# A change to a kernel

A Trainium2 kernel in raw Bass. Each change is traced through the code before it is run; then its result is given, and at the end why.

## The inputs

The reference program's inputs, by name, type and shape:

~~~text
x: float32 [12500, 128]
src: int32 [200000]
dst: int32 [200000]
edge_attr_128: float32 [200000, 128]
L0_gnn_W0: float32 [256, 128]
L0_gnn_b0: float32 [128]
L0_gnn_W1: float32 [256, 128]
L0_gnn_b1: float32 [128]
L0_gnn_W2: float32 [256, 128]
L0_gnn_b2: float32 [128]
L1_gnn_ln1_g: float32 [128]
L1_gnn_ln1_b: float32 [128]
L1_gnn_W: float32 [128, 128]
L1_gnn_att_src: float32 [4, 32]
L1_gnn_att_dst: float32 [4, 32]
L1_gnn_gat_b: float32 [128]
L1_gnn_ln2_g: float32 [128]
L1_gnn_ln2_b: float32 [128]
L1_gnn_w1: float32 [128, 256]
L1_gnn_b1: float32 [256]
L1_gnn_w2: float32 [256, 128]
L1_gnn_b2: float32 [128]
L2_gnn_eps: float32 []
L2_gnn_W1: float32 [128, 256]
L2_gnn_g1: float32 [256]
L2_gnn_b1: float32 [256]
L2_gnn_W2: float32 [256, 128]
L2_gnn_g2: float32 [128]
L2_gnn_b2: float32 [128]
~~~

## The kernel

This version passes the check below. Parts that the changes do not touch are left out, as marked.

~~~python
from contextlib import ExitStack, contextmanager
import concourse.bass as bass
from concourse import mybir
F32 = mybir.dt.float32
I32 = mybir.dt.int32
ALU = mybir.AluOpType
ACT = mybir.ActivationFunctionType
AX_X = mybir.AxisListType.X
N = 12500
E = 200000
D = 128
P = 128
CH = 500
# ... lines 14 to 16 left out
TILE = 128
HALF = 16
GT = 8
GPH = HALF // GT
NHALF = 98
NIT = NHALF // 2
NTILE = NHALF * HALF
NGRP = NTILE // GT
EP = NTILE * TILE
GE = GT * TILE
W = 80
H = 4
C = D // H
XW = D + 2 * H
EPS = 1e-5
FAR = 1e30
GT4 = 4
W4 = 64
NGRP4 = NTILE // GT4
REG = 12800
# ... lines 37 to 43 stand in the diff
        with ExitStack() as self.stage_ctx:
            yield
            sems, self.stage_sems = self.stage_sems, []
            with self.nc.Block() as block:
                @block.sync
                def _(sp):
                    for x in sems:
                        sp.sem_clear(x)
    def sem(self, name):
        x = self.stage_ctx.enter_context(self.nc.semaphore(name))
        self.stage_sems.append(x)
        return x
    def pool_sem(self):
        return self.pool_sems.pop()
    def sb(self, name, shape, dt=F32):
        return self.ctx.enter_context(self.nc.sbuf_tensor(name, shape, dt))
    def hbm(self, name, shape, dt=F32):
        return self.nc.dram_tensor(name, shape, dt, kind="Internal").ap()
    def col(self, t, c):
        return t[:, bass.ds(c * CH, CH)]
    def bank(self, first, c, n=CH):
        return self.psum[:, bass.ds((c % 2) * 512 + first * 512, n)]
def allocate(net):
    net.A = net.sb("regionA", [P, REG])
    net.B = net.sb("regionB", [P, REG])
    net.C = net.sb("regionC", [P, NSUB * XW])
    net.work = net.sb("work", [P, 2 * HALF * XW])
    net.onehot = net.sb("onehot", [P, 2, HALF, W])
    net.src_n = net.sb("src_n", [P, NTILE + 4 * HALF])
    net.rel_n = net.sb("rel_n", [P, NTILE + 2 * HALF])
    net.index = net.sb("index", [P, 2, 2 * HALF], I32)
    net.base = net.sb("base", [1, NGRP4], I32)
    net.base_now = net.sb("base_now", [1, NGRP4], I32)
    net.rounds = net.sb("rounds", [1, 2], I32)
    net.offset = net.sb("offset", [P, 1])
    net.due = net.sb("due", [1, NIT + 1], I32)
    net.window0 = net.sb("window0", [P, W])
    net.window = net.sb("window", [P, W])
    net.ident = net.sb("ident", [P, P])
    net.mean_w = net.sb("mean_w", [P, P])
    net.ones = net.sb("ones", [P, P])
    net.eps = net.sb("eps", [P, 1])
    net.psum = net.ctx.enter_context(net.nc.psum_tensor("psum", [P, 8 * 512], F32))
    net.wtmp = net.sb("weights", [P, 2 * 2 * D + 4 * D + 24])
    net.small = net.sb("small", [P, 160])
    net.turn = net.sb("turn", [P, CH])
    net.rows = net.sb("rows", [P, 4 * XW])
    net.XT = net.hbm("x_transposed", [D, N])
    net.HT = net.hbm("h_transposed", [D, N])
    net.ES = net.hbm("edge_sum", [D, N])
    net.TA = net.hbm("rows_a", [N, D])
    net.TB = net.hbm("rows_b", [N, D])
    net.XH = net.hbm("attention_rows", [N, XW])
    net.XHT = net.hbm("projected_transposed", [D, N])
    net.DEALT = net.hbm("dealt_lists", [2, P, NTILE])
    net.UNDEALT = net.hbm("undealt_lists", [2, P, NTILE])
    net.DST = net.hbm("dst_padded", [P + EP + GPH * GE])
    net.RELROW = net.hbm("edge_columns", [NHALF, 2, HALF // 2 * TILE])
    net.BASE4 = net.hbm("group_bases_attention", [NGRP4], I32)
    net.FLAG = net.hbm("segment_flags", [NTILE, H, 2, TILE])
    net.CHAIN = net.hbm("tile_chain", [5, NTILE])
    net.BASE = net.hbm("group_bases", [NGRP], I32)
def each_chunk(eng, body, count=NCH):
    with eng.Fori(0, count // 2) as i:
        for k in range(2):
            body(eng.snap(i * 2 + k), k)
    for c in range(count // 2 * 2, count):
        body(c, c % 2)
def each_pair(eng, body):
    with eng.Fori(0, NIT // 2) as j:
        for k in range(2):
            body(eng.snap(j * 2 + k), k)
    body(NIT - 1, 0)
def stage_index(net, i, parity):
    return net.nc.vector.tensor_copy(
        net.index[:, :, :].rearrange("p a t -> p (a t)")[:, bass.ds(parity * 2 * HALF, 2 * HALF)],
        net.src_n[:, bass.ds(i * 2 * HALF, 2 * HALF)])
def slot(net, k, width=CH):
    return net.work[:, k * 512:k * 512 + width]
def rows_bring(net, pool, s, region, ready):
    pool.sem_inc(s["turned"], 2)
    def bring(c, k):
        pool.wait_ge(ready, c + 3)
        pool.wait_ge(s["turned"], c + 1)
        net.nc.gpsimd.tensor_copy(slot(net, k), net.col(region, c)).then_inc(s["brought"], 1)
    each_chunk(pool, bring)
def rows_turn_step(net, pe, s, first):
    def turn(c, k):
        pe.wait_ge(s["brought"], c + 1)
        pe.wait_ge(s["rows"], c + 1)
        for j in range(4):
            t = net.nc.tensor.transpose(
                net.psum[0:SUB, (first + k) * 512 + j * D:(first + k) * 512 + (j + 1) * D],
                net.work[:, k * 512 + j * SUB:k * 512 + (j + 1) * SUB], net.ident[:, :])
        t.then_inc(s["turned"], 1)
    return turn
def rows_copy_step(net, eng, copy, s, first, region):
    def out(c, k):
        eng.wait_ge(s["turned"], c + 3)
        copy(region[0:SUB, bass.ds(c * 4 * D, 4 * D)],
             net.psum[0:SUB, (first + k) * 512:(first + k + 1) * 512]).then_inc(s["rows"], 1)
    return out
def rows_store(net, sp, s, region, table, width=D):
    with sp.Fori(0, NCH) as c:
        sp.wait_ge(s["rows"], c + 3)
        sp.dma_start(table[bass.ds(c * CH, CH), :].rearrange("(t p) f -> p t f", p=SUB),
# ... lines 150 to 152 left out
def staggered(eng, *steps):
    steps = sorted(steps, key=lambda x: -x[0])
    lead, least = steps[0][0], steps[-1][0]
    def turn(t, parity):
        for lag, step in steps:
            if not isinstance(t, int):
                step(eng.snap(t - lag), (parity - lag) % 2)
            elif 0 <= t - lag < NCH:
                step(t - lag, (parity - lag) % 2)
    pairs = (NCH + least - lead) // 2
    for t in range(least, lead):
        turn(t, t)
    with eng.Fori(0, pairs) as i:
        for k in range(2):
            turn(eng.snap(i * 2 + (lead + k)), lead + k)
# ... lines 168 to 181 left out
def inverse_steps_tensor(net, pe, s, used, spread_bank=lambda k: 2 + k):
# ... lines 183 to 191 left out
    def spread(c, k):
        pe.wait_ge(s["inverse"], c + 1)
        pe.wait_ge(used, c + 3 - banks)
        at = spread_bank(k) * 512
# ... lines 196 to 201 left out
def inverse_steps_scalar(net, act, s, centred, tokens=2):
# ... lines 203 to 213 left out
def inverse_steps_vector(net, dve, s, use, spread_bank=lambda k: 2 + k):
# ... lines 215 to 221 left out
def prepare(net):
# ... lines 223 to 247 left out
    before, after, joins, joined_next, single = (mini(k) for k in range(5))
# ... lines 249 to 258 left out
    with nc.Block() as block:
# ... lines 260 to 268 left out
        def _(sp):
            sp.wait_ge(filled, 2)
            for name, to, sem in (("dst", dst_i, loaded_d), ("src", src_i, loaded_s)):
# ... lines 272 to 291 left out
            sp.dma_start(net.base[:, 0:NGRP], net.BASE.rearrange("(a g) -> a g", a=1)).then_inc(loaded_b, 16)
# ... lines 293 to 300 left out
            for a in range(2):
                sp.dma_start(net.RELROW[:, a, :].rearrange("p (q e) -> p q e", e=TILE),
                             rel4_f.rearrange("p (q a e) -> p a q e", a=2, e=TILE)[:, a]).then_inc(wrote, 16)
# ... lines 304 to 310 left out
        def _(dve):
# ... lines 312 to 375 left out
            V.tensor_tensor(joined_next, dt[:, :, TILE - 1], after, ALU.not_equal).then_inc(quick, 1)
# ... lines 377 to 439 left out
def normalise(net, tag, first=False, keep=False, table=None):
    nc = net.nc
    A, B, Cc = net.A, net.B, net.C
# ... lines 443 to 446 left out
    with nc.Block() as block:
        @block.sync
        def _(sp):
# ... lines 450 to 456 left out
            with sp.Fori(0, NCH) as c:
# ... lines 458 to 464 left out
                sp.wait_ge(s["rows"], c + 3)
# ... lines 466 to 520 left out
        def _(act):
            act.sem_inc(s["dev"], 2)
            act.sem_inc(s["rows"], 2)
# ... lines 524 to 533 left out
def due_chunks(net, eng, first, past, body, before=None):
# ... lines 535 to 541 left out
def aggregate(net, tag, table=None, extra=None, follow=None):
    nc = net.nc
    A, Cc = net.A, net.C
    S = 2
    ST, SG = 2 * HALF // S, 2 * GPH // S
    rows = [net.work[:, h * ST * XW:h * ST * XW + ST * D] for h in range(S)]
    rows3 = [r.rearrange("p (t f) -> p t f", f=D) for r in rows]
    piles = [net.C[:, REG + h * SG * W:REG + (h + 1) * SG * W] for h in range(S)]
    onehot = net.onehot[:, :, :, :].rearrange("p a t w -> p (a t) w")
# ... lines 551 to 558 left out
    onehot_ready = name("onehot")
    gathered = [net.pool_sem() for _ in range(S)]
    summed = name("summed")
    added = net.sem(f"{tag}_added")
    cleared, moved = net.sem(f"{tag}_cleared"), net.sem(f"{tag}_moved")
    piled = name("piled") if extra == "count" else onehot_ready
    with nc.Block() as block:
# ... lines 566 to 570 left out
        def _(pool):
            R = pool.value_load(net.rounds[0:1, 0:1], min_val=1, max_val=256)
            with pool.Fori(0, R) as r:
                def gather(i, k):
                    n = pool.snap(r * NIT + i)
                    pool.wait_ge(index_ready, r * staged + i + 1)
                    for h in range(S):
                        pool.wait_ge(summed[h], n * SG + SG)
                        pool.sem_inc(moved, 1)
                        for t in range(ST):
                            pool.indirect_dma_start(
                                rows3[h][:, t, :], None, table,
                                bass.IndirectOffsetOnAxis(ap=net.index[:, k, h * ST + t:h * ST + t + 1], axis=0)
                            ).then_inc(gathered[h], 16)
# ... lines 585 to 590 left out
        def _(pe):
# ... lines 592 to 596 left out
            with pe.Fori(0, R) as r:
                with pe.Fori(0, NIT) as i:
                    n = pe.snap(r * NIT + i)
                    for h in range(S):
                        pe.wait_ge(piled[h], n + 1)
                        pe.wait_ge(gathered[h], n * 16 * ST + 16 * ST)
                        pe.wait_ge(added, n * 2 * GPH + h * SG + SG)
                        for q in range(SG):
                            for k in range(GT):
                                t = q * GT + k
                                last = nc.tensor.matmul(bank_of(h, q, 0),
                                                        rows3[h][:, t, :], onehot[:, h * ST + t, :],
                                                        start=(k == 0), stop=(k == GT - 1))
# ... lines 610 to 613 left out
                    if dense:
                        with pe.If(i < NIT - 1):
# ... lines 616 to 619 left out
        def _(dve):
# ... lines 621 to 626 left out
            nc.vector.tensor_copy(net.base_now[:, 0:NGRP], net.base[:, 0:NGRP]).then_inc(cleared, 1)
            dve.wait_ge(cleared, 1)
            dve.sem_inc(added, 2 * GPH)
# ... lines 630 to 632 left out
            with dve.Fori(0, R) as r:
                def compare(i, h):
                    dve.wait_ge(summed[h], (r * NIT + i) * SG + SG)
                    nc.vector.tensor_tensor(
                        onehot[:, h * ST:(h + 1) * ST, :],
# ... lines 638 to 640 left out
                        ALU.is_equal).then_inc(onehot_ready[h], 1)
                    if extra == "count":
                        dve.wait_ge(onehot_ready[h], r * NIT + i + 1)
                        nc.vector.tensor_reduce(
                            piles[h].rearrange("p (q w) -> p q w", w=W),
                            onehot[:, h * ST:(h + 1) * ST, :].rearrange("p (q k) w -> p q w k", k=GT),
                            AX_X, ALU.add).then_inc(piled[h], 1)
                def add(i, h):
                    n = r * NIT + i
                    for q in range(SG):
                        at = dve.value_load(net.base_now[0:1, bass.ds(i * 2 * GPH + h * SG + q, 1)],
                                            min_val=0, max_val=N)
                        dve.wait_ge(summed[h], n * SG + 2 * SG)
                        dve.wait_ge(added, n * 2 * GPH + 2 * GPH + h * SG + q)
                        if extra:
                            nc.vector.tensor_tensor(Cc[0:high[1], bass.ds(at, W)], Cc[0:high[1], bass.ds(at, W)],
                                                    bank_of(h, q, 1),
                                                    ALU.add)
                        nc.vector.tensor_tensor(A[:, bass.ds(at, W)], A[:, bass.ds(at, W)],
                                                bank_of(h, q, 0), ALU.add
                                                ).then_inc(added, 1)
                def all_added(count):
                    dve.wait_ge(added, count + 2 * GPH)
                    dve.sem_inc(moved, 1)
                for h in range(S):
                    compare(0, h)
                with dve.Fori(0, NIT - 1) as i:
                    following = dve.snap(i + ahead)
                    stage_index(net, following, following % 2).then_inc(index_ready, 1)
                    for h in range(S):
                        add(i, h)
                        if follow and h == S - 1:
                            due_chunks(net, dve, i, i + 1, lambda c: follow.vector(dve, c),
                                       lambda: all_added((r * NIT + i) * 2 * GPH + 2 * GPH))
                        compare(dve.snap(i + 1), h)
# ... lines 676 to 679 left out
                nc.vector.tensor_scalar(window, window, float(W), None, ALU.add)
                nc.vector.tensor_scalar(net.base_now[:, 0:NGRP], net.base_now[:, 0:NGRP], float(W), float(N),
                                        ALU.add, ALU.min).then_inc(cleared, 1)
                dve.wait_ge(cleared, r + 2)
            if follow:
                due_chunks(net, dve, NIT - 1, None, lambda c: follow.vector(dve, c),
                           lambda: all_added(R * (NIT * 2 * GPH)))
def edge_pass(net, table):
# ... lines 688 to 694 stand in the diff
             for h in range(2)] for k in range(2)]
    onehot = [net.onehot[:, h, :, :] for h in range(2)]
    staged = [net.wtmp[0:W, h * 512:(h + 1) * 512] for h in range(2)]
    bank = lambda k: net.psum[:, k * 512:(k + 1) * 512]
# ... lines 699 to 707 stand in the diff
        turn(0, eng.snap(r * NIT), 0)
        with eng.Fori(0, NIT // 2) as j:
            for k in range(2):
                i = eng.snap(j * 2 + (1 + k))
                turn(i, eng.snap(r * NIT + i), 1 - k)
    with nc.Block() as block:
        @block.gpsimd
        def _(pool):
            R = pool.value_load(net.rounds[0:1, 0:1], min_val=1, max_val=256)
            with pool.Fori(0, R) as r:
                pool.wait_ge(cleared, r + 1)
# ... lines 719 to 731 stand in the diff
            sp.dma_start(net.src_n[:, 0:NTILE], net.DEALT[0]).then_inc(lists, 16)
            sp.dma_start(net.rel_n[:, 0:NTILE], net.DEALT[1]).then_inc(lists, 16)
            sp.dma_start(net.base[:, 0:NGRP], net.BASE.rearrange("(a g) -> a g", a=1)).then_inc(lists, 16)
            R = sp.value_load(net.rounds[0:1, 0:1], min_val=1, max_val=256)
# ... lines 736 to 762 stand in the diff
            for h in range(2):
                act.sem_inc(copied[h], 1)
            R = act.value_load(net.rounds[0:1, 0:1], min_val=1, max_val=256)
            with act.Fori(0, R) as r:
# ... lines 767 to 773 stand in the diff
                        S.copy(staged[h], bank(h)[0:W, :]).then_inc(copied[h], 1)
                each(act, r, turn)
        @block.tensor
        def _(pe):
            T = nc.tensor
            for h in range(2):
                pe.sem_inc(packed[h], 1)
                pe.sem_inc(turned[h], 1)
            R = pe.value_load(net.rounds[0:1, 0:1], min_val=1, max_val=256)
            with pe.Fori(0, R) as r:
                pe.wait_ge(cleared, r + 1)
                def turn(i, n, k):
                    for h in range(2):
# ... lines 787 to 792 stand in the diff
                                             onehot[h][:, t, :], both[k][h][:, :, t * D:(t + 1) * D],
                                             start=(t == q * GT), stop=(t == q * GT + GT - 1))
                        m.then_inc(packed[h], 1)
                        pe.wait_ge(copied[h], n + 2)
                        pe.wait_ge(added[h], n + 1)
                        for x in range(2 * GPH):
                            t = T.transpose(bank(2 + h)[:, x * W:(x + 1) * W], staged[h][:, x * D:(x + 1) * D],
                                            net.ident[0:W, 0:W])
                        t.then_inc(turned[h], 1)
                each(pe, r, turn)
# ... lines 803 to 814 stand in the diff
            dve.wait_ge(lists, 48)
            V.tensor_copy(net.base_now[:, 0:NGRP], net.base[:, 0:NGRP]).then_inc(cleared, 1)
            R = dve.value_load(net.rounds[0:1, 0:1], min_val=1, max_val=256)
            with dve.Fori(0, R) as r:
                dve.wait_ge(cleared, r + 1)
                def compare(i, n, h):
                    if n is not None:
                        dve.wait_ge(packed[h], n + 1)
                    V.tensor_tensor(onehot[h], net.rel_n[:, bass.ds(i * 2 * HALF + h * HALF, HALF)].unsqueeze(2)
                                    .broadcast_to([P, HALF, W]),
                                    window.unsqueeze(1).broadcast_to([P, HALF, W]),
                                    ALU.is_equal).then_inc(onehot_ready[h], 1)
                def add(i, n, k, h):
                    _, at = nc.values_load_multi_w_load_instructions(
                        net.base_now[0:1, bass.ds(i * 2 * GPH + h * GPH, GPH)], engines=(mybir.EngineType.DVE,),
                        min_val=0, max_val=N,
                        skip_runtime_bounds_check_because="base_now is kept at N or below where it is written")
                    dve.wait_ge(turned[h], n + 2)
                    dve.wait_ge(added[1 - h], n + (2 if h else 1))
                    for q in range(GPH):
                        if q:
                            dve.wait_ge(sums, n * 6 + h * 3 + 2)
                        for a in range(2):
                            region = A if a == k else Cc
                            done = added[h] if (q, a) == (GPH - 1, 1) else sums
                            V.tensor_tensor(region[:, bass.ds(at[q], W)], region[:, bass.ds(at[q], W)],
                                            bank(2 + h)[:, (2 * q + a) * W:(2 * q + a + 1) * W], ALU.add
# ... lines 842 to 852 stand in the diff
                            compare(i, n, 1)
                        else:
                            compare(i + 1 if first else dve.snap(i + 1), dve.snap(n + 1), 0)
                stage_index(net, 0, 0).then_inc(index_ready, 1)
                compare(0, None, 0)
                each(dve, r, turn)
                n = dve.snap(r * NIT + (NIT - 1))
                for h in range(2):
                    add(NIT - 1, n, 0, h)
                V.tensor_scalar(window, window, float(W), None, ALU.add)
                V.tensor_scalar(net.base_now[:, 0:NGRP], net.base_now[:, 0:NGRP], float(W), float(N),
                                ALU.add, ALU.min).then_inc(cleared, 1)
class Sage:
    dense = True
    def __init__(self, net, tag, weight, bias, table, first=False):
        self.net, self.table, self.first = net, table, first
        self.weight, self.bias = net.dram[weight], net.dram[bias]
# ... lines 870 to 873 left out
        self.h, self.brought, self.turned, self.rows = s("h"), s("brought"), s("turned"), s("rows")
        self.rows_free, self.stored = s("rows_free"), s("stored")
    def sync(self, sp):
        net = self.net
# ... lines 878 to 881 left out
        with sp.Fori(0, NCH) as c:
            store_rows(sp, self, c, self.table, D)
    def vector_begin(self, dve):
        pass
    def vector(self, dve, c):
        net = self.net
        V = net.nc.vector
        if self.first:
# ... lines 890 to 896 left out
        net = self.net
# ... lines 898 to 904 left out
    def scalar(self, act):
        net = self.net
        act.sem_inc(self.brought, 1)
        act.sem_inc(self.turned, 1)
        act.sem_inc(self.rows, 1)
        act.wait_ge(self.weights, 32)
        with act.Fori(0, NCH) as c:
            act.wait_ge(self.product, c + 1)
            act.wait_ge(self.turned, c + 1)
            net.nc.scalar.activation(net.turn[:, :], dense(net, 0), ACT.Relu, bias=self.b)
# ... lines 915 to 917 left out
def dense(net, k, n=CH, high=P):
    return net.psum[0:high, (4 + k) * 512:(4 + k) * 512 + n]
def turn_rows(net, pe, f, c, k=3):
    pe.wait_ge(f.rows, c + 1)
    for j in range(4):
        t = net.nc.tensor.transpose(net.psum[0:SUB, (4 + k) * 512 + j * D:(4 + k) * 512 + (j + 1) * D],
                                    net.turn[:, j * SUB:(j + 1) * SUB], net.ident[:, :])
    t.then_inc(f.turned, 1)
def copy_rows(net, act, f, c, k=3):
    act.wait_ge(f.turned, c + 2)
    act.wait_ge(f.rows_free, c + 1)
    net.nc.scalar.copy(net.rows[0:SUB, 0:4 * D], dense(net, k, 4 * D, SUB)).then_inc(f.rows, 1)
def store_rows(sp, f, c, table, width):
    sp.wait_ge(f.rows, c + 2)
    sp.dma_start(table[bass.ds(c * CH, CH), :].rearrange("(t p) f -> p t f", p=SUB),
                 f.net.rows[0:SUB, 0:4 * width].rearrange("p (t f) -> p t f", f=width)
# ... lines 934 to 936 left out
class Project:
    dense = True
    def __init__(self, net, tag):
        self.net = net
# ... lines 941 to 948 left out
        self.brought, self.turned, self.rows, self.rows_free = s("brought"), s("turned"), s("rows"), s("rows_free")
        self.stored, self.carried, self.kept = s("stored"), s("carried"), s("kept")
        self.ws, self.bs = net.wtmp[:, 0:2 * D], net.small[:, 5:6]
        self.w = net.wtmp[:, 264:264 + XW]
# ... lines 953 to 957 left out
    def sync(self, sp):
        net = self.net
        sp.dma_start(self.ws.rearrange("p (k n) -> p k n", k=2),
                     net.dram["L0_gnn_W2"].rearrange("(k p) n -> p k n", k=2)).then_inc(self.weights, 16)
        sp.dma_start(self.w[:, 0:D], net.dram["L1_gnn_W"]).then_inc(self.weights, 16)
        for to, name in ((self.bs, "L0_gnn_b2"), (self.gain, "L1_gnn_ln1_g"), (self.shift, "L1_gnn_ln1_b")):
            sp.dma_start(to, net.dram[name].rearrange("(p a) -> p a", a=1)).then_inc(self.weights, 16)
        for to, name in ((self.a_s, "L1_gnn_att_src"), (self.a_d, "L1_gnn_att_dst")):
            sp.dma_start(to, net.dram[name].rearrange("h (c a) -> (h c) a", a=1)).then_inc(self.weights, 16)
        sp.sem_inc(self.rows_free, 1)
        with sp.Fori(0, NCH) as c:
            at = sp.snap(c * CH)
            sp.wait_ge(self.average, c + 1)
            sp.dma_start(net.C[:, bass.ds(at, CH)], net.XT[:, bass.ds(at, CH)]).then_inc(self.x_loaded, 16)
            sp.wait_ge(self.x, c + 1)
            sp.sem_inc(self.carried, 1)
            sp.dma_start(net.XT[:, bass.ds(at, CH)], net.B[:, bass.ds(at, CH)]).then_inc(self.x_saved, 16)
            sp.wait_ge(self.h, c + 1)
            sp.dma_start(net.HT[:, bass.ds(at, CH)], net.B[:, bass.ds(at, CH)]).then_inc(self.h_saved, 16)
# ... lines 977 to 979 left out
            sp.dma_start(net.XHT[:, bass.ds(at, CH)], net.A[:, bass.ds(at, CH)]).then_inc(self.kept, 16)
        sp.wait_ge(self.kept, 16 * NCH)
    def vector_begin(self, dve):
        V, net = self.net.nc.vector, self.net
# ... lines 984 to 996 left out
        V.tensor_copy(self.w[:, D:XW], dense(net, 2, 2 * H)).then_inc(self.joined, 1)
    def vector(self, dve, c):
        net = self.net
        V, A, B, Cc = net.nc.vector, net.col(net.A, c), net.col(net.B, c), net.col(net.C, c)
# ... lines 1001 to 1011 left out
        V.scalar_tensor_tensor(out=B, in0=Cc, scalar=0.0, in1=A, op0=ALU.max, op1=ALU.mult).then_inc(self.h, 1)
# ... lines 1013 to 1020 left out
        T, net = self.net.nc.tensor, self.net
# ... lines 1022 to 1028 left out
    def tensor(self, pe, c):
        net = self.net
        T, A, B = net.nc.tensor, net.col(net.A, c), net.col(net.B, c)
        pe.wait_ge(self.average, c + 1)
        pe.wait_ge(self.rows, c + 1)
# ... lines 1034 to 1047 left out
        T.matmul(dense(net, 2, high=2 * H), self.w[:, D:XW], net.turn[:, :], start=True, stop=True
                 ).then_inc(self.turned, 1)
    def scalar(self, act):
        net = self.net
        S = net.nc.scalar
        act.sem_inc(self.turned, 1)
        act.sem_inc(self.rows, 1)
        act.wait_ge(self.weights, 112)
        with act.Fori(0, NCH) as c:
# ... lines 1057 to 1069 left out
            S.activation(net.turn[:, :], net.col(net.A, c), ACT.Identity, bias=self.shift, scale=self.gain).then_inc(self.brought, 1)
# ... lines 1071 to 1077 left out
            S.copy(net.rows[0:SUB, 2 * XW:4 * XW], dense(net, 3, 2 * XW, SUB)).then_inc(self.rows, 1)
def gat_pass(net):
    nc = net.nc
    A, B, Cc, V = net.A, net.B, net.C, net.nc.vector
# ... lines 1082 to 1094 left out
    held = [Cc[:, spare + 384:spare + 384 + XW], net.wtmp[:, 3 * P:3 * P + XW]]
# ... lines 1096 to 1108 left out
    onehot = [x.rearrange("p (t w) -> p t w", w=W4) for x in onehot_flat]
# ... lines 1110 to 1118 left out
    gathered = [net.pool_sem() for _ in range(3)]
    lists, cleared, index_ready, moved = sem("lists"), sem("cleared"), sem("index"), sem("moved")
    tables = [sem("tables0"), sem("tables1")]
    taken, score_ready, onehot_ready = sem("taken"), sem("score_ready"), sem("onehot")
# ... lines 1123 to 1130 left out
    message, summed, added = [[sem(f"{k}{h}") for h in range(2)] for k in ("message", "summed", "added")]
    packed, held_ready = [[sem(f"{k}{h}") for h in range(2)] for k in ("packed", "held")]
# ... lines 1133 to 1142 left out
    with nc.Block() as block:
        @block.gpsimd
        def _(pool):
            R = pool.value_load(net.rounds[0:1, 1:2], min_val=1, max_val=256)
            with pool.Fori(0, R) as r:
                pool.wait_ge(cleared, r + 1)
                def gather(j, n, s, k, f3, f2):
                    pool.wait_ge(index_ready, r * (NIT + 2) + j + 1)
                    pool.wait_ge(packed[1], n + 1)
                    pool.sem_inc(moved, 1)
                    for t in range(2 * HALF):
                        pool.indirect_dma_start(
                            ring[s][:, t, :], None, net.XH,
                            bass.IndirectOffsetOnAxis(ap=net.index[:, k, t:t + 1], axis=0)).then_inc(gathered[s], 16)
                each(pool, r, gather)
        @block.sync
        def _(sp):
# ... lines 1160 to 1162 left out
            with sp.Fori(0, R) as r:
                sp.wait_ge(cleared, r + 1)
                def tell(j, n, s, k, f3, f2):
                    at = sp.snap(j * 2 * HALF)
                    sp.wait_ge(message[1], n + 1)
# ... lines 1168 to 1173 left out
                    sp.dma_start(last[k], net.UNDEALT[1, :, bass.ds(at, 2 * HALF)]).then_inc(tables[k], 16)
                    sp.wait_ge(own_ready, n + 1)
                    sp.sem_inc(moved, 1)
                    half = j * 2 if isinstance(j, int) else sp.snap(j * 2)
                    for a in range(2):
                        sp.dma_start(flipped[a * W4:(a + 1) * W4, :].rearrange("p (h f) -> p h f", h=2),
                                     net.RELROW[bass.ds(half, 2), a, :].unsqueeze(0)
                                     .broadcast_to([W4, 2, HALF // 2 * TILE])).then_inc(rel_loaded, 16)
                each(sp, r, tell)
        @block.scalar
        def _(act):
            S = nc.scalar
# ... lines 1186 to 1189 left out
            with act.Fori(0, R) as r:
                act.wait_ge(cleared, r + 1)
                act.sem_inc(moved, 1)
                def hold(n, h):
                    act.wait_ge(packed[h], n + (4 if h else 1))
# ... lines 1195 to 1198 left out
                def turn(j, n, s, k, f3, f2):
                    _, at = nc.values_load_multi_w_load_instructions(
                        net.base_now[0:1, bass.ds(j * 2 * GQ, 2 * GQ)], engines=(mybir.EngineType.Activation,),
                        min_val=0, max_val=N,
                        skip_runtime_bounds_check_because="base_now is kept at N or below where it is written")
                    act.wait_ge(chained, n + 1)
                    for g in range(2 * GQ):
                        x = S.copy(cuts[:, g * P:(g + 1) * P].rearrange("p (a w) -> p a w", a=2),
                                   own_table[:, bass.ds(at[g], W4)].unsqueeze(1).broadcast_to([2 * H, 2, W4]))
                    x.then_inc(cut, 1)
                    act.wait_ge(gathered[s], (r * fills3[s] + f3) * 512 + 512)
                    act.wait_ge(scored, n + 1)
                    S.copy(heads4(score_of[k]), ring[s][:, :, D:D + H]).then_inc(taken, 1)
                    if not isinstance(j, int):
                        hold(act.snap(n - 1), 0)
                    act.wait_ge(own_ready, n + 2)
                    act.wait_ge(scored, n + 2)
                    S.copy(own_edge, bank(4)[:, 0:256]).then_inc(own_copied, 1)
                    act.wait_ge(change_ready, n + 1)
                    S.activation(alpha, change, ACT.Exp).then_inc(alpha_ready, 1)
                    act.wait_ge(scored, n + 3)
                    S.activation(ring[s][:, :, D:D + H], u4[:, 0], ACT.Exp)
                    S.activation(factors, u[:, 0:P], ACT.Exp)
                    S.activation(own_p, u[:, P:2 * P], ACT.Exp).then_inc(weighed, 1)
                    if not isinstance(j, int):
                        hold(act.snap(n - 1), 1)
# ... lines 1225 to 1229 left out
        def _(pe):
# ... lines 1231 to 1233 left out
            pe.sem_inc(packed[1], 3)
# ... lines 1235 to 1237 left out
            with pe.Fori(0, R) as r:
                pe.wait_ge(cleared, r + 1)
                pe.sem_inc(moved, 1)
                over = r
                def sums_of(n, s, k, h):
                    pe.wait_ge(onehot_ready, (n + 1) + over)
                    pe.wait_ge(message[h], n + (3 if h else 1))
# ... lines 1245 to 1251 left out
                    m.then_inc(packed[h], 1)
# ... lines 1253 to 1260 left out
                def turn(j, n, s, k, f3, f2):
                    first = isinstance(j, int)
                    pe.wait_ge(taken, n + 1)
                    pe.wait_ge(scored, n + 2)
                    T.transpose(score_t, score_of[k], net.ident[:, :]).then_inc(score_ready, 1)
                    pe.wait_ge(alpha_copied, n + 1)
                    pe.wait_ge(cut, n + 1)
                    pe.sem_inc(moved, 1)
                    for g in range(2 * GQ):
                        t = T.transpose(bank(1)[:, g * 2 * H:(g + 1) * 2 * H], cuts[:, g * P:(g + 1) * P],
                                        net.ident[64:64 + 2 * H, 64:64 + 2 * H])
                    t.then_inc(windows, 1)
                    if not first:
                        sums_of(pe.snap(n - 1), (s + 2) % 3, 1 - k, 0)
                    pe.wait_ge(blocks_ready, n + 2)
                    pe.wait_ge(ends_ready, n + 1)
                    T.matmul(bank(1)[0:H, 64:128], sel, ends, start=True, stop=True)
                    T.matmul(bank(1)[0:H, 128:129], net.ident[64:64 + 2 * H, 64:64 + H], cuts[:, 0:1],
                             start=True, stop=True)
                    T.matmul(bank(1)[0:H, 129:130], net.ident[64:64 + 2 * H, 64 + H:64 + 2 * H], cuts[:, 0:1],
                             start=True, stop=True).then_inc(chained, 1)
                    if not first:
                        lift(pe.snap(n - 1), 0)
                    pe.wait_ge(flipped_ready, n + 1)
                    pe.wait_ge(own_copied, n + 2)
                    for q in range(HALF):
                        m = T.matmul(bank(4)[:, q * 16:(q + 1) * 16], flipped[:, q * P:(q + 1) * P],
                                     blocks[:, q // 2 * 16:q // 2 * 16 + 16], start=True, stop=True)
                    m.then_inc(own_ready, 1)
                    pe.wait_ge(carried_ready, n + 1)
                    T.matmul(bank(1)[:, 192:256], sel_t, carried, start=True, stop=True).then_inc(spread, 1)
                    pe.wait_ge(max_ready, n + 1)
                    T.transpose(max_e, back, net.ident[:, :]).then_inc(max_turned, 1)
                    pe.wait_ge(alpha_ready, n + 1)
                    T.matmul(bank(1)[:, 256:257], head_select(net), alpha, start=True, stop=True)
                    T.matmul(bank(1)[:, 257:258], den_select, alpha, start=True, stop=True).then_inc(alpha_spread, 1)
                    if not first:
                        sums_of(pe.snap(n - 1), (s + 2) % 3, 1 - k, 1)
                        lift(pe.snap(n - 1), 1)
# ... lines 1300 to 1305 left out
        def _(dve):
            for h in range(2):
                dve.sem_inc(added[h], 1)
            dve.sem_inc(message[1], 2)
# ... lines 1310 to 1337 left out
            with dve.Fori(0, R) as r:
# ... lines 1339 to 1345 left out
                def compare(j, k):
                    V.tensor_tensor(onehot[k], net.rel_n[:, bass.ds(j * 2 * HALF, 2 * HALF)].unsqueeze(2)
                                    .broadcast_to([P, 2 * HALF, W4]),
                                    window.unsqueeze(1).broadcast_to([P, 2 * HALF, W4]),
                                    ALU.is_equal).then_inc(onehot_ready, 1)
                def add(j, n, h, mark):
                    _, at = nc.values_load_multi_w_load_instructions(
# ... lines 1353 to 1378 left out
                def turn(j, n, s, k, f3, f2):
                    first = isinstance(j, int)
# ... lines 1381 to 1406 left out
                    stage_index(net, 2 if first else dve.snap(j + 2), k).then_inc(index_ready, 1)
# ... lines 1408 to 1464 left out
                    for h in range(2):
                        x = ring[s][:, h * HALF:(h + 1) * HALF, :]
                        by_head = x[:, :, 0:D].rearrange("p t (h c) -> p t h c", h=H)
                        V.tensor_tensor(by_head, by_head, heads4(factors)[:, h * HALF:(h + 1) * HALF].unsqueeze(3)
                                        .broadcast_to([P, HALF, H, C]), ALU.mult).then_inc(message[h], 1)
# ... lines 1470 to 1484 left out
def gat_merge(net):
    nc = net.nc
    A, B, Cc, V = net.A, net.B, net.C, net.nc.vector
    s = {k: net.sem(f"gm_{k}") for k in ("xh", "turned", "step", "packed", "back", "rows", "spread", "merged",
# ... lines 1489 to 1493 left out
    rows = [net.work[0:2 * H, 1600 + k * 512:1600 + k * 512 + CH] for k in range(2)]
    shifted = net.small[0:H, 60:60 + 2 * H]
    select = [net.wtmp[0:2 * H, 668 + k * P:668 + (k + 1) * P] for k in range(2)]
    with nc.Block() as block:
# ... lines 1498 to 1502 left out
        def _(pe):
# ... lines 1504 to 1515 left out
            pe.wait_ge(s["packed"], 1)
            def flip(c, k):
                pe.wait_ge(s["rows"], c + 1)
# ... lines 1519 to 1522 left out
            def widen(c, k):
                pe.wait_ge(s["rows"], c + 3)
# ... lines 1525 to 1535 left out
        def _(act):
            act.sem_inc(s["rows"], 2)
            def out(c, k):
                act.wait_ge(s["back"], c + 3)
                act.wait_ge(s["spread"], c + 1)
                nc.scalar.copy(rows[k], net.psum[0:2 * H, (2 + k) * 512:(2 + k) * 512 + CH]).then_inc(s["rows"], 1)
            each_chunk(act, out)
        @block.vector
        def _(dve):
            count = [0]
            def done(ins):
# ... lines 1547 to 1562 left out
            V.reciprocal(both3[:, :, 0:H], total).then_inc(s["packed"], 1)
            dve.sem_inc(s["merged"], 2)
            dve.wait_ge(s["xh"], 80)
            def merge(c, k):
                dve.wait_ge(s["spread"], c + 3)
                at = (4 + 2 * k) * 512
# ... lines 1569 to 1578 left out
def gat_output(net):
    nc = net.nc
    A, B, Cc = net.A, net.B, net.C
# ... lines 1582 to 1588 left out
    with nc.Block() as block:
        @block.sync
        def _(sp):
            sp.dma_start(B[:, 0:N], net.HT).then_inc(s["h"], 16)
            sp.dma_start(w1, net.dram["L1_gnn_w1"]).then_inc(s["weights"], 16)
            sp.dma_start(w2.rearrange("p (k n) -> p k n", k=2),
                         net.dram["L1_gnn_w2"].rearrange("(k p) n -> p k n", k=2)).then_inc(s["weights"], 16)
            for to, name in ((gain, "L1_gnn_ln2_g"), (bias, "L1_gnn_ln2_b"), (gat_b, "L1_gnn_gat_b"),
                             (b2, "L1_gnn_b2")):
                sp.dma_start(to, net.dram[name].rearrange("(p a) -> p a", a=1)).then_inc(s["weights"], 16)
# ... lines 1599 to 1672 left out
def gin_output(net):
    nc = net.nc
    A, B, Cc = net.A, net.B, net.C
# ... lines 1676 to 1687 left out
        V = nc.vector
# ... lines 1689 to 1699 left out
    with nc.Block() as block:
        @block.sync
        def _(sp):
            sp.dma_start(net.ES, Cc[:, 0:N]).then_inc(s["kept"], 16)
            sp.dma_start(B[:, 0:N], net.HT).then_inc(s["h"], 16)
            sp.dma_start(w1, net.dram["L2_gnn_W1"]).then_inc(s["weights"], 16)
            sp.dma_start(w2.rearrange("p (k n) -> p k n", k=2),
                         net.dram["L2_gnn_W2"].rearrange("(k p) n -> p k n", k=2)).then_inc(s["weights"], 16)
# ... lines 1708 to 1711 left out
            for to, name in ((g2, "L2_gnn_g2"), (b2, "L2_gnn_b2")):
                sp.dma_start(to, net.dram[name].rearrange("(p a) -> p a", a=1)).then_inc(s["weights"], 16)
# ... lines 1714 to 1717 left out
        def _(dve):
# ... lines 1719 to 1727 left out
            def statistics(c, k):
                dve.wait_ge(s["first"], c + 1)
# ... lines 1730 to 1774 left out
        def _(pe):
            pe.wait_ge(s["weights"], 144)
            def up(c, k, done, free):
# ... lines 1778 to 1782 left out
                m.then_inc(done, 1)
# ... lines 1784 to 1801 left out
class Finish:
    dense = True
    def __init__(self, net, tag, out):
        self.net, self.out = net, out
        s = lambda k: net.sem(f"{tag}_{k}")
        self.x_loaded, self.es_loaded, self.summed, self.half = s("x"), s("edge_sum"), s("summed"), s("half")
        self.brought, self.turned, self.rows = s("brought"), s("turned"), s("rows")
# ... lines 1809 to 1811 left out
        net = self.net
# ... lines 1813 to 1820 left out
    def vector(self, dve, c):
        net = self.net
        V = net.nc.vector
# ... lines 1824 to 1829 left out
        V.tensor_tensor(net.turn[:, :], net.col(net.A, c), self.x, ALU.add).then_inc(self.summed, 1)
# ... lines 1831 to 1835 left out
    def scalar(self, act):
        act.sem_inc(self.rows, 1)
# ... lines 1838 to 1841 left out
        net = Net(nc, ctx, dram)
# ... lines 1843 to 1866 left out
def kernel(**inputs):
# ... lines 1868 to 1871 left out
    arrays, dram = {}, {}
    for name in INPUTS:
# ... lines 1874 to 1877 left out
        dram[name] = nc.dram_tensor(f"in_{name}", a.shape, mybir.dt.from_np(a.dtype),
# ... lines 1879 to 1883 left out
~~~

## The check

Each version is built for the chip and then run in the instruction-level simulator with its race detector on. The run must end, and the outputs must be finite and agree with the reference within bounds. A version can fail by a data race, a semaphore race, a deadlock, NaN or inf, wrong values, a read of memory that it has not written, or a refusal by the build. The simulator fills memory that was never written with NaN and refuses most reads of bytes that still belong to an earlier tile.

## Change 1, to the kernel above

~~~diff
--- before.py
+++ after.py
@@ -37,7 +37,7 @@
 class Net:
     def __init__(self, nc, ctx, dram):
         self.nc, self.ctx, self.dram = nc, ctx, dram
-        self.pool_sems = [ctx.enter_context(nc.semaphore(f"pool_dma{k}")) for k in range(23)]
+        self.pool_sems = [ctx.enter_context(nc.semaphore(f"pool_dma{k}")) for k in range(25)]
         self.stage_sems, self.stage_ctx = [], None
     @contextmanager
     def stage(self):
@@ -688,7 +688,6 @@
     nc = net.nc
     A, B, Cc, V = net.A, net.B, net.C, net.nc.vector
     WIDE = HALF * D
-    rows = [net.work[:, h * HALF * XW:h * HALF * XW + WIDE] for h in range(2)]
     attr = [B[:, (2 + h) * WIDE:(3 + h) * WIDE] for h in range(2)]
     msgs = [[B[:, (4 * k + h) * WIDE:(4 * k + h + 1) * WIDE] for h in range(2)] for k in range(2)]
     both = [[B[:, (2 * k + h) * WIDE:(2 * k + h + 3) * WIDE].rearrange("p (k r) -> p k r", k=3)[:, ::2, :]
@@ -699,9 +698,11 @@
     window = bank(4)[:, 0:W]
     sem = lambda k: net.sem(f"ep_{k}")
     two = lambda k: [net.sem(f"ep_{k}{h}") for h in range(2)]
-    gathered = [net.pool_sem() for _ in range(2)]
+    gathered = [[net.pool_sem() for _ in range(2)] for _ in range(2)]
     lists, cleared, index_ready, moved = sem("lists"), sem("cleared"), sem("index"), sem("moved")
-    attr_loaded, message, relued, onehot_ready = two("attr"), two("message"), two("relued"), two("onehot")
+    attr_loaded, relued, onehot_ready = two("attr"), two("relued"), two("onehot")
+    laid = [two("laid_even"), two("laid_odd")]
+    held = [(NIT + 1) // 2, NIT // 2]
     packed, copied, turned, added = two("packed"), two("copied"), two("turned"), two("added")
     sums = sem("sums")
     def each(eng, r, turn):
@@ -719,13 +720,13 @@
                 def gather(i, n, k):
                     pool.wait_ge(index_ready, r * (NIT + 1) + i + 1)
                     for h in range(2):
-                        pool.wait_ge(message[h], n + 1)
+                        pool.wait_ge(laid[k][h], (r * held[k] + (i - k) // 2) * 32 + 32)
                         pool.sem_inc(moved, 1)
                         for t in range(HALF):
                             pool.indirect_dma_start(
-                                rows[h][:, t * D:(t + 1) * D], None, table,
-                                bass.IndirectOffsetOnAxis(ap=net.index[:, k, h * HALF + t:h * HALF + t + 1], axis=0)
-                            ).then_inc(gathered[h], 16)
+                                msgs[k][h][:, t * D:(t + 1) * D], None, table,
+                                bass.IndirectOffsetOnAxis(ap=net.index[:, k, h * HALF + t:h * HALF + t + 1], axis=0),
+                                compute_op=ALU.add).then_inc(gathered[k][h], 16)
                 each(pool, r, gather)
         @block.sync
         def _(sp):
@@ -736,27 +737,33 @@
             with sp.Fori(0, R) as r:
                 sp.wait_ge(cleared, r + 1)
                 sp.sem_inc(moved, 1)
-                with sp.Fori(0, NIT) as i:
-                    n = sp.snap(r * NIT + i)
+                def bring(to, i, h, done):
+                    slots = to.rearrange("p (q f) -> p q f", q=GPH)
+                    edge = net.dram["edge_attr_128"]
+                    for q in range(GPH):
+                        if isinstance(i, int) and (i, h, q) == (NIT - 1, 1, GPH - 1):
+                            rest = E - (NGRP - 1) * GE
+                            sp.dma_start(slots[0:rest // GT, q, :], edge[E - rest:E, :].rearrange(
+                                "(p k) f -> p (k f)", k=GT)).then_inc(done, 16)
+                        else:
+                            sp.dma_start(slots[:, q, :], edge[bass.ds((2 * i + h) * HALF * TILE + q * GE, GE), :]
+                                         .rearrange("(p k) f -> p (k f)", p=P)).then_inc(done, 16)
+                def turn(i, n, k):
                     for h in range(2):
                         sp.wait_ge(packed[h], n + 1)
-                        slots = attr[h].rearrange("p (q f) -> p q f", q=GPH)
-                        edge = net.dram["edge_attr_128"]
-                        at = (2 * i + h) * HALF * TILE
-                        sp.dma_start(slots[:, 0, :], edge[bass.ds(at, GE), :].rearrange(
-                            "(p k) f -> p (k f)", p=P)).then_inc(attr_loaded[h], 16)
-                        if h == 0:
-                            sp.dma_start(slots[:, 1, :], edge[bass.ds(at + GE, GE), :].rearrange(
-                                "(p k) f -> p (k f)", p=P)).then_inc(attr_loaded[h], 16)
-                            continue
-                        with sp.If(i < NIT - 1):
-                            more = nc.s_assert_within(at + GE, 0, E - GE)
-                            sp.dma_start(slots[:, 1, :], edge[bass.ds(more, GE), :].rearrange(
-                                "(p k) f -> p (k f)", p=P)).then_inc(attr_loaded[h], 16)
-                        with sp.Else():
-                            rest = E - (NGRP - 1) * GE
-                            sp.dma_start(slots[0:rest // GT, 1, :], edge[E - rest:E, :].rearrange(
-                                "(p k) f -> p (k f)", k=GT)).then_inc(attr_loaded[h], 16)
+                        bring(attr[h], i, h, attr_loaded[h])
+                        if not isinstance(i, int) or i < NIT - 1:
+                            bring(msgs[1 - k][h], i + 1, h, laid[1 - k][h])
+                for h in range(2):
+                    sp.wait_ge(packed[h], r * NIT + 1)
+                    sp.sem_inc(moved, 1)
+                    bring(msgs[0][h], 0, h, laid[0][h])
+                with sp.Fori(0, (NIT - 3) // 2) as j:
+                    for k in range(2):
+                        i = sp.snap(j * 2 + k)
+                        turn(i, sp.snap(r * NIT + i), k)
+                for i in range(NIT - 3, NIT):
+                    turn(i, sp.snap(r * NIT + i), i % 2)
         @block.scalar
         def _(act):
             S = nc.scalar
@@ -767,7 +774,7 @@
                 act.wait_ge(cleared, r + 1)
                 def turn(i, n, k):
                     for h in range(2):
-                        act.wait_ge(message[h], n + 2)
+                        act.wait_ge(gathered[k][h], (r * held[k] + (i - k) // 2) * 256 + 256)
                         S.activation(msgs[k][h], msgs[k][h], ACT.Relu).then_inc(relued[h], 1)
                         act.wait_ge(packed[h], n + 2)
                         act.wait_ge(turned[h], n + 1)
@@ -787,6 +794,7 @@
                         pe.wait_ge(onehot_ready[h], r * (NIT + 1 - h) + i + 1)
                         pe.wait_ge(copied[h], n + 1)
                         pe.wait_ge(relued[h], n + 1)
+                        pe.wait_ge(attr_loaded[h], n * 32 + 32)
                         for q in range(GPH):
                             for t in range(q * GT, (q + 1) * GT):
                                 m = T.matmul(bank(h)[0:W, q * 2 * D:(q + 1) * 2 * D].rearrange("p (a f) -> p a f", a=2),
@@ -803,12 +811,10 @@
         @block.vector
         def _(dve):
             for h in range(2):
-                dve.sem_inc(message[h], 1)
                 dve.sem_inc(added[h], 1)
             V.memset(A[:, :], 0.0)
             V.memset(Cc[:, 0:REG], 0.0)
-            for h in range(2):
-                V.memset(attr[h], 0.0)
+            V.memset(B[:, 0:6 * WIDE], 0.0)
             V.tensor_copy(window, net.window0[:, :])
             V.memset(net.src_n[:, NTILE:], 0.0)
             V.memset(net.rel_n[:, NTILE:], 0.0)
@@ -842,11 +848,10 @@
                                             ).then_inc(done, 1)
                 def turn(i, n, k):
                     first = isinstance(i, int)
+                    if not first:
+                        dve.wait_ge(gathered[1 - k][1], (r * held[1 - k] + (i - 2 + k) // 2) * 256 + 256)
                     stage_index(net, i + 1 if first else dve.snap(i + 1), 1 - k).then_inc(index_ready, 1)
                     for h in range(2):
-                        dve.wait_ge(gathered[h], n * 256 + 256)
-                        dve.wait_ge(attr_loaded[h], n * 32 + 32)
-                        V.tensor_tensor(msgs[k][h], rows[h], attr[h], ALU.add).then_inc(message[h], 1)
                         if not first:
                             add(dve.snap(i - 1), dve.snap(n - 1), 1 - k, h)
                         if h == 0:
~~~

### Trace

1. The diff by hunk:
 - `pool_sems` goes from 23 to 25.
 - `rows` in `net.work` is removed.
 - `gathered` becomes a 2 by 2 set `[parity][half]`. `message` goes; `laid[parity][half]` and `held = [25, 24]` come.
 - Pool waits on `laid[k][h]` and gathers with `compute_op=ALU.add` straight into `msgs[k][h]`.
 - SP gets `bring`, brings edge rows into `attr[h]` and also into `msgs[1 - k][h]` for `i + 1`, and peels the last three trips.
 - ACT waits on `gathered[k][h]` instead of `message`.
 - PE gets a wait on `attr_loaded[h]`.
 - DVE memsets `B[:, 0:6 * WIDE]`, drops the add and its two waits, and gets one wait on `gathered[1 - k][1]` before `stage_index`.

2. Layout. WIDE is 2048. `msgs[0]` is B 0 to 4095, `attr` 4096 to 8191, `msgs[1]` 8192 to 12287. `both[0][0]` takes thirds 0 and 2 of 0 to 6143, which are `msgs[0][0]` and `attr[0]`. `both[1][1]` starts at 3*2048 and takes `attr[1]` and `msgs[1][1]`. 6*WIDE = 12288 is below REG = 12800. No new SBUF is used.

3. Names. `edge_pass` pops four pool semaphores instead of two, and the list grows by exactly two. `laid` and `attr_loaded` come from `net.sem`, so the stage clears them. The printed hunks leave no use of `message` or `rows`; the `rows` names elsewhere are other locals.

4. Counts of `laid`. Each `bring` issues two DMAs, 32 in all. Per round, `laid[0]` gets trip 0 from the prologue and trips 2, 4, ..., 48: 25 brings. `laid[1]` gets 1, 3, ..., 47: 24. That matches `held`.
 Pool trip i=0, r=0 waits 32; i=1 (k=1) waits (0+0)*32+32 = 32; i=2 waits 64; i=48 waits 24*32+32 = 800, the round's total. At r=1, i=0 it waits 25*32+32 = 832. The Trainium skill (DMA page) says only the full increment means landed, and warns about two DMAs in flight on one semaphore. Both DMAs here are awaited together at the full 32. Can the next bring on that semaphore be in flight too? Bring i+2 waits `packed[h]` at (n+1)+1, which needs matmul n, which needs `relued`, which needs the gather that passed this wait. It cannot.

5. SP trips. `(NIT - 3) // 2` is 23, so the loop covers i=0..45 and the Python tail 46, 47, 48. The short load is wanted for (48, 1, 1). For `attr` it is reached in turn 48; for `msgs[0]` in turn 47 with integer i+1 = 48. rest = 200000 - 195*1024 = 320, so 40 partitions. The (48, 1, 0) load is rows 199680-1024 = 198656 to 199679, inside E. The largest register trip is i+1 = 46: (2*46+1)*2048 + 1024 + 1024 = 192512, inside E.

6. Reuse of `msgs[1 - k][h]` by SP. Turn n waits `packed[h]` at n+1; `packed` starts at 1, so matmuls through n-1 are complete, including the last reader of that parity. ACT's in-place Relu of n-1 precedes that matmul through `relued`. At a round start `packed` at r*49+1 covers trip 48, and `msgs[1]` was last used in trip 47. Reuse of `attr[h]` is under the same wait. On round 0 SP first waits `cleared`, incremented by a DVE copy that follows the B memset on the same in-order queue, with the `lists` wait between.

7. The accumulate. The skill's DMA page allows accumulate only on SWDGE, and it is issued by gpsimd. It also warns that an accumulate beside any access of the same bytes loses a write. The base bytes are awaited through `laid`, the sixteen gathers of a half hit separate 128-column blocks, and ACT waits all 256. The column layout of `msgs` is the one `attr` had, tile t = q*8+k, so the sum matches the removed row plus attribute.

8. Counts of `gathered`. Sixteen gathers of 16 give 256. ACT at i=3 (k=1) waits (1)*256+256 = 512, the second odd gather. At r=1, i=0: 25*256+256, right. Can gather i+2 add to this semaphore before ACT waits? It needs `laid` of i+2, which needs matmul n, after this Relu. Closed.

9. Index buffer. DVE turn i overwrites `index[1 - k]`, read by gathers of trip i-1. The new wait names only half 1: (i-2+k)//2 for i=1, k=1 is 0, waiting 256; for i=2, k=0 it is 0, waiting 256 on parity 1... parity 1-k = 1, trip 1, right; i=48, k=0 gives 23, waiting 24*256, trip 47, right. Who covers half 0? The previous DVE turn ended with `compare(i + 1 ..., n + 1, 0)`, which waits `packed[0]` at n+2; seen from turn i it means matmul n-1 half 0 is complete, hence `relued[0]`, hence `gathered[1-k][0]` full. This holds also after `turn(0)`, whose compare carries a register n. At the round start `stage_index(net, 0, 0)` and turn 0 follow `add` of trip 48 for both halves, which waits `turned`. That closes both halves.

10. Could this wait meet other increments? The next gather on `gathered[1 - k]` is trip i+1, whose index is staged just after the wait. No.

11. `attr_loaded`. PE waits n*32+32; one bring per trip, next one only after `packed` n+2. `copied`, `relued` and `onehot_ready` waits stay.

12. Deadlock. DVE turn i waits gather i-1. That needs the index staged in turn i-2 and the bring in SP turn i-2, which needs matmul i-3. Matmul i-3 half 1 needs `compare` in DVE turn i-3, and PE's `added[0]` at (i-3)+1 needs add of i-4, also in DVE turn i-3. All are earlier. First trips: the prologue brings 0, index 0 is staged before the loop, PE's matmul 0 needs compare(0, 0) and compare(0, 1) in turn 0. No cycle.

13. Unwritten or non-finite data. In trip 48 half 1, partitions 40 to 127 of slot 1 in `msgs[0]` hold trip 46's relued messages, to which the gather adds padded rows. These are finite, and they are overwritten in the next round.

14. Expression `(i - 2 + k) // 2` passes through -1 at i=1 before k is added; the final value is 0. How the builder lowers `//` is not shown. The register count on SP grows somewhat with the extra dynamic loads; no figure can be formed.

15. Forecast: no fault found. The riskiest new access is `stage_index` over indices of half 0 with no direct wait; `compare`'s `dve.wait_ge(packed[h], n + 1)` of the preceding turn closes it. The remaining doubt is builder treatment of the new expressions and of the accumulating gather.

Verdict before the run: it passes the check (chance of passing: 82 in 100).

### Result

The version passed the check. It also gave the right result on a Trainium2 chip.

## Why change 1 passed

A near version failed with a semaphore race:

~~~text
SemaphoreRace: Pool (I-11192) increments semaphore 113:pool_dma13 from 256 to 272 and is not ordered after Activation (I-11641)'s wait for it >= 256, which can be met by Pool (I-11068) (incremented it to 16), Pool (I-11071) (incremented it to 32), Pool (I-11074) (incremented it to 48), Pool (I-11077) (incremented it to 64), Pool (I-11080) (incremented it to 80), Pool (I-11083) (incremented it to 96), Pool (I-11086) (incremented it to 112), Pool (I-11089) (incremented it to 128), Pool (I-11092) (incremented it to 144), Pool (I-11095) (incremented it to 160), Pool (I-11098) (incremented it to 176), Pool (I-11101) (incremented it to 192), Pool (I-11104) (incremented it to 208), Pool (I-11107) ( [cut]
~~~

From that version to this one:

~~~diff
--- before.py
+++ after.py
@@ -38,5 +38,5 @@
     def __init__(self, nc, ctx, dram):
         self.nc, self.ctx, self.dram = nc, ctx, dram
-        self.pool_sems = [ctx.enter_context(nc.semaphore(f"pool_dma{k}")) for k in range(23)]
+        self.pool_sems = [ctx.enter_context(nc.semaphore(f"pool_dma{k}")) for k in range(25)]
         self.stage_sems, self.stage_ctx = [], None
     @contextmanager
@@ -699,5 +699,5 @@
     sem = lambda k: net.sem(f"ep_{k}")
     two = lambda k: [net.sem(f"ep_{k}{h}") for h in range(2)]
-    gathered = [net.pool_sem() for _ in range(2)]
+    gathered = [[net.pool_sem() for _ in range(2)] for _ in range(2)]
     lists, cleared, index_ready, moved = sem("lists"), sem("cleared"), sem("index"), sem("moved")
     attr_loaded, relued, onehot_ready = two("attr"), two("relued"), two("onehot")
@@ -727,5 +727,5 @@
                                 msgs[k][h][:, t * D:(t + 1) * D], None, table,
                                 bass.IndirectOffsetOnAxis(ap=net.index[:, k, h * HALF + t:h * HALF + t + 1], axis=0),
-                                compute_op=ALU.add).then_inc(gathered[h], 16)
+                                compute_op=ALU.add).then_inc(gathered[k][h], 16)
                 each(pool, r, gather)
         @block.sync
@@ -775,5 +775,5 @@
                 def turn(i, n, k):
                     for h in range(2):
-                        act.wait_ge(gathered[h], n * 256 + 256)
+                        act.wait_ge(gathered[k][h], (r * held[k] + (i - k) // 2) * 256 + 256)
                         S.activation(msgs[k][h], msgs[k][h], ACT.Relu).then_inc(relued[h], 1)
                         act.wait_ge(packed[h], n + 2)
@@ -850,5 +850,5 @@
                     first = isinstance(i, int)
                     if not first:
-                        dve.wait_ge(gathered[1], n * 256)
+                        dve.wait_ge(gathered[1 - k][1], (r * held[1 - k] + (i - 2 + k) // 2) * 256 + 256)
                     stage_index(net, i + 1 if first else dve.snap(i + 1), 1 - k).then_inc(index_ready, 1)
                     for h in range(2):
~~~

The riskiest place is ACT's wait for a gathered half. Pool may issue trip 1 while trip 0 is still in flight: `stage_index` for trip 1 runs in DVE's `turn(0)` with no wait on a gather, and SP fills `msgs[1][h]` in its own turn 0.

The near version counted both trips on one `gathered[h]`. ACT waited `n * 256 + 256`, which is 256 for trip 0. The first gather of trip 1 raises the count from 256 to 272. The message shows this increment on pool_dma13, unordered with ACT's wait for 256. It does not name the half or the trip; trips 0 and 1 of one half are what the counts give.

Here `.then_inc(gathered[k][h], 16)` splits the count by parity. The next increment on the same semaphore belongs to trip i+2. Pool must first pass `laid[k][h]`, whose bring follows SP's `packed[h]` wait. That wait needs the matmul of trip i, which needs `relued[h]`, incremented after ACT's wait.

The deciding rule is the one the message applies: an increment that a wait did not count must be ordered after that wait or after the increments that the wait counted. The Trainium skill's DMA page gives the chip side: two DMAs in flight on one semaphore can fill each other's count, so one semaphore is needed per in-flight slot.

The trace in hindsight. The forecast was right. Step 8 decided it: it asked whether gather i+2 can increment before ACT waits, and closed it through `laid`, the matmul and the Relu. Step 10 did the same for DVE's wait. Step 9 rightly found that half 0 of the index buffer is covered by `compare`'s `packed[0]` wait.

Step 14 left open how `//` is lowered and the register count; the build and both passing runs settle these for this kernel, and step 15's doubt about the accumulating gather too.

To carry over. When a change lets DMAs of the next trip start in a second buffer before the consumer has waited for the current trip, check that each buffer has its own completion semaphore, and trace that the next increment on it comes after the consumer's wait or after the increments which that wait counts.
